# A change to a kernel

A Trainium2 kernel in raw Bass. Each change is traced through the code before it is run; then its result is given, and at the end why.

## The inputs

From the reference program:

~~~python
kernel_name = 'mk_gnn_resnorm_d4_gnn_r32_76b927'
~~~

The reference program's inputs, by name, type and shape:

~~~text
x: float32 [3125, 128]
src: int32 [100000]
dst: int32 [100000]
L0_gnn_W: float32 [128, 128]
L0_gnn_b: float32 [128]
L0_gnn_gamma: float32 [128]
L0_gnn_beta: float32 [128]
L1_gnn_We1: float32 [128, 128]
L1_gnn_be1: float32 [128]
L1_gnn_ln_g: float32 [128]
L1_gnn_ln_b: float32 [128]
L1_gnn_We2: float32 [128, 128]
L1_gnn_be2: float32 [128]
L1_gnn_Wg1: float32 [128, 512]
L1_gnn_as1: float32 [2, 256]
L1_gnn_ad1: float32 [2, 256]
L1_gnn_bg1: float32 [512]
L1_gnn_Ws1: float32 [128, 512]
L1_gnn_bs1: float32 [512]
L1_gnn_Wg2: float32 [512, 256]
L1_gnn_as2: float32 [2, 128]
L1_gnn_ad2: float32 [2, 128]
L1_gnn_bg2: float32 [256]
L1_gnn_Ws2: float32 [512, 256]
L1_gnn_bs2: float32 [256]
L1_gnn_Wd1: float32 [256, 128]
L1_gnn_bd1: float32 [128]
L1_gnn_Wd2: float32 [128, 128]
L1_gnn_bd2: float32 [128]
L2_gnn_W: float32 [128, 128]
L2_gnn_b: float32 [128]
L3_gnn_W1: float32 [128, 128]
L3_gnn_b1: float32 [128]
L3_gnn_W2: float32 [128, 128]
L3_gnn_b2: float32 [128]
~~~

## The kernel

This version passes the check below. Parts that the changes do not touch are left out, as marked.

~~~python
from contextlib import ExitStack, contextmanager
import concourse.bass as bass
from concourse import mybir
F32 = mybir.dt.float32
BF16 = mybir.dt.bfloat16
F16 = mybir.dt.float16
I32 = mybir.dt.int32
U8 = mybir.dt.uint8
ALU = mybir.AluOpType
ACT = mybir.ActivationFunctionType
AX = mybir.AxisListType.X
P = 128
NODES = 3125
EDGES = 100000
CH = 128
TILES = -(-NODES // P)
PADDED = TILES * P
LAST = NODES - (TILES - 1) * P
BANK = 512
BANKS = -(-NODES // BANK)
# ... lines 21 to 27 stand in the diff
EPS = 1e-5
class Kept:
    pass
def bank_width(b):
    return BANK if b < BANKS - 1 else LASTBANK
def make_constants(nc, k):
    step = k.sem("constants_step")
# ... lines 35 to 61 stand in the diff
    full = EDGES // P - (GROUPS - 1) * P
    tail = EDGES % P
    with nc.Block() as block:
        @block.sync
        def _(sp):
            for rows, edges in ((k.dst_rows, k.dst), (k.src_rows, k.src)):
                sp.dma_start(rows[:, 0:GROUPS - 1, :],
                             edges[0:whole].rearrange("(g p e) -> p g e", p=P, e=P)).then_inc(loaded, 16)
                sp.dma_start(rows[0:full, GROUPS - 1, :],
                             edges[whole:whole + full * P].rearrange("(p e) -> p e", e=P)).then_inc(loaded, 16)
                sp.dma_start(rows[full:full + 1, GROUPS - 1, 0:tail],
                             edges[whole + full * P:EDGES].rearrange("(p e) -> p e", p=1)).then_inc(loaded, 16)
            sp.wait_ge(loaded, 6 * 16)
def make_edge_tables(nc, k):
    step = k.sem("tables_step")
    turned = k.sem("tables_turned")
    dve_done = k.sem("tables_values")
    dst_flat = k.dst_rowsf[:, :, :]
    big = 1.0e6
# ... lines 81 to 101 stand in the diff
                nc.vector.tensor_scalar(k.cand_lo[:, :, g], k.cand_lo[:, :, g], k.chunk_number[:, g:g + 1],
                                        None, ALU.add).then_inc(step, 1)
            dve.wait_ge(step, 2 + 2 * GROUPS)
            nc.vector.tensor_reduce(k.range_part[:, 0, :], k.cand_lo[:, :, :], AX, ALU.min)
# ... lines 106 to 113 stand in the diff
            nc.vector.scalar_tensor_tensor(k.hi[:, :], k.lo[:, :], 1.0, k.hi[:, :], ALU.add,
                                           ALU.max).then_inc(step, 1)
            dve.wait_ge(step, base + 4)
            nc.vector.tensor_tensor(k.take[:, :], k.hi[:, :], k.lo[:, :], ALU.subtract).then_inc(step, 1)
            dve.wait_ge(step, base + 5)
            nc.vector.tensor_scalar(k.take[:, :], k.take[:, :], 1.0 / STEP, (STEP - 1) / (2 * STEP),
                                    ALU.mult, ALU.add).then_inc(step, 1)
            dve.wait_ge(step, base + 6)
            nc.vector.tensor_scalar(k.take[:, :], k.take[:, :], ROUND, None, ALU.add).then_inc(step, 1)
# ... lines 123 to 290 stand in the diff
    return row[:, :].unsqueeze(1).broadcast_to([P, TILES, row.shape[1]])
def along(col, width=CH):
    return col[:, :].unsqueeze(2).broadcast_to([P, TILES, width])
def load_inputs(nc, k):
    loaded = k.sem("inputs_loaded")
    cleared = k.sem("x_pad_cleared")
    with nc.Block() as block:
        @block.vector
        def _(dve):
            nc.vector.memset(k.x[:, TILES - 1, :], 0.0).then_inc(cleared, 1)
        @block.sync
        def _(sp):
            n = 0
            for tile, source in k.loads:
                sp.dma_start(tile, source, allow_slow_non_contiguous=True).then_inc(loaded, 16)
                n += 1
            sp.dma_start(k.x[:, 0:TILES - 1, :],
                         k.x_dram[0:(TILES - 1) * P, :].rearrange("(t p) c -> p t c", p=P)).then_inc(loaded, 16)
# ... lines 309 to 314 stand in the diff
    with nc.Block() as block:
        @block.tensor
        def _(pe):
            for b in range(BANKS):
# ... lines 319 to 321 left out
                last.then_inc(turned, 1)
        @block.scalar
        def _(act):
            for b in range(0, BANKS, 2):
                act.wait_ge(turned, b + 1)
                n = len(tiles[b]) * P
                nc.scalar.copy(out[:, b * BANK:b * BANK + n], k.ps[:, b, 0:n])
        @block.vector
        def _(dve):
            for b in range(1, BANKS, 2):
                dve.wait_ge(turned, b + 1)
                n = len(tiles[b]) * P
                nc.vector.tensor_copy(out[:, b * BANK:b * BANK + n], k.ps[:, b, 0:n])
def times_weights(nc, k, name, sources, finish):
    ready = k.sem(f"{name}_ready")
# ... lines 337 to 346 left out
def layer_norm(nc, k, name, rows, out, gain=None, bias=None):
    step = k.sem(f"{name}_norm_step")
    rooted = k.sem(f"{name}_norm_rooted")
    scaled = k.sem(f"{name}_norm_scaled")
    with nc.Block() as block:
        @block.vector
        def _(dve):
# ... lines 354 to 369 left out
            if gain is not None:
                dve.wait_ge(scaled, 1)
                nc.vector.tensor_tensor(out[:, :, 0:CH], out[:, :, 0:CH], over_tiles(gain), ALU.mult).then_inc(scaled, 1)
# ... lines 373 to 375 left out
        def _(act):
            act.wait_ge(step, 3)
            nc.scalar.activation(k.std[:, :], k.var[:, :], ACT.Sqrt).then_inc(rooted, 1)
# ... lines 379 to 399 stand in the diff
    with nc.Block() as block:
        @block.vector
        def _(dve):
            n = 0
            source = rows
            if scale is not None:
                nc.vector.tensor_tensor(rest[:, :, :], rows[:, :, 0:CH], along(scale), ALU.mult).then_inc(step, 1)
                n += 1
                source = rest
                dve.wait_ge(step, n)
            for i in range(3):
                nc.vector.tensor_copy(k.parts[i][:, :, :], source[:, :, 0:CH]).then_inc(step, 1)
                n += 1
                dve.wait_ge(step, n)
                if i < 2:
# ... lines 415 to 418 left out
                    source = rest
def sum_over_edges(nc, k, name, loops):
# ... lines 421 to 423 left out
    wide = k.counts_cast
    def in_pairs(eng, body):
        with eng.Fori(0, TILES // 2) as h:
            body(h * 2 + 1, 1)
            body(h * 2 + 2, 0)
# ... lines 429 to 433 left out
    with nc.Block() as block:
        @block.gpsimd
        def _(pool):
            nc.gpsimd.memset(k.aggT[:, NODES:PADDED], 0.0)
            nc.gpsimd.memset(k.scrap[:, 0:1], 0.0).then_inc(cast_free, 2)
        def caster(eng, copy, mine):
            def body(t, parity):
# ... lines 441 to 463 left out
        def _(pe):
            def tile(t, parity, cast_count, first=False):
                pe.wait_ge(cast[parity], cast_count)
                for i in range(3):
                    for b in range(BANKS):
                        w = bank_width(b)
                        last = nc.tensor.matmul(
                            k.ps[:, b, 0:w], k.parts[i][:, bass.ds(t, 1), :].rearrange("p t c -> p (t c)"),
                            wide[:, parity, b * BANK:b * BANK + w], start=(first and i == 0), stop=True,
                            skip_group_check=not (first and i == 0))
# ... lines 474 to 478 left out
            if loops:
                for t in range(TILES):
                    w = P if t < TILES - 1 else LAST
                    for i in range(3):
                        last = nc.tensor.matmul(k.ps2[:, t * P:t * P + w], k.parts[i][:, t, :],
                                                k.ident16[:, 0:w], start=False, stop=True,
                                                skip_group_check=True)
# ... lines 486 to 491 left out
def gcn_batch_norm_layer(nc, k):
# ... lines 493 to 497 left out
        def _(pe):
            nc.tensor.transpose(k.ps[:, 7, 0:P], k.w_l0[:, :], k.ident[:, :]).then_inc(weights_ready, 1)
        @block.scalar
        def _(act):
            act.wait_ge(weights_ready, 1)
            nc.scalar.copy(k.w_l0t[:, :], k.ps[:, 7, 0:P])
    r = k.rows_a
    r_step = k.sem("l0_relu_step")
    def finish(block, ready):
        @block.vector
        def _(dve):
            def body(tiles):
                for t in tiles:
                    last = nc.vector.scalar_tensor_tensor(r[:, t, :], k.ps2[:, t * P:(t + 1) * P],
                                                          k.dinv[:, t:t + 1], k.b_l0[:, :], ALU.mult, ALU.add)
                last.then_inc(r_step, 1)
            to_psum_ready(dve, ready, body)
        @block.scalar
        def _(act):
            act.wait_ge(r_step, BANKS)
            nc.scalar.activation(r[:, :, :], r[:, :, :], ACT.Relu)
    times_weights(nc, k, "l0", [(k.aggT, k.w_l0t[:, :])], finish)
    total = k.sem("l0_bn_total")
    step = k.sem("l0_bn_step")
# ... lines 522 to 531 left out
        def _(pe):
            sum_nodes(0, r)
            pe.wait_ge(step, 3)
            sum_nodes(1, squared)
# ... lines 536 to 557 left out
        def _(act):
            act.wait_ge(step, 4)
            nc.scalar.activation(k.bn_a[:, :], k.bn_b[:, :], ACT.Sqrt).then_inc(rooted, 1)
    layer_norm(nc, k, "l0", r, k.x)
def add_bias_rows(nc, k, name, sources, bias, out, residual=None, relu=False):
    step = k.sem(f"{name}_bias_step")
    def finish(block, ready):
        @block.vector
        def _(dve):
            for b in range(BANKS):
                lo, hi = 4 * b, min(4 * b + 4, TILES)
# ... lines 569 to 579 left out
        def _(act):
            nc.scalar.activation(rows[:, :, :], rows[:, :, :], ACT.Relu)
def load_attention(nc, k, slot, source, destination):
    loaded = k.sem(f"attention_loaded_{k.layer}")
# ... lines 584 to 586 left out
        def _(sp):
            for i, v in enumerate((source, destination)):
                sp.dma_start(slot[:, i * n:(i + 1) * n],
                             v.rearrange("h c -> (h c)").partition_broadcast(P)).then_inc(loaded, 16)
            sp.wait_ge(loaded, 32)
    scrap = slot[:, 2 * n:2 * n + 2048]
# ... lines 593 to 604 left out
def scale_sources(nc, k):
    step = k.sem(f"scale_step_{k.layer}")
    turned = k.sem(f"scale_turned_{k.layer}")
# ... lines 608 to 645 left out
    turned = k.sem(f"max_turned_{tag}")
    step = k.sem(f"max_step_{tag}")
# ... lines 648 to 688 left out
        def _(pe):
            pe.wait_ge(scanned, TILES + 1)
            for t in range(TILES):
                last = nc.tensor.transpose(k.ps2[:, t * P:(t + 1) * P], best[:, t * P:(t + 1) * P], k.ident[:, :])
            last.then_inc(turned, 1)
        @block.scalar
        def _(act):
            act.wait_ge(step, 11)
            nc.scalar.activation(k.own[:, :], k.own[:, :], ACT.Exp)
# ... lines 698 to 717 left out
        def _(act):
            for b in range(0, BANKS, 2):
                w = bank_width(b)
                act.wait_ge(spread, b + 1)
                nc.scalar.copy(out[:, b * BANK:b * BANK + w], k.ps[:, b, 0:w])
# ... lines 723 to 735 left out
    turned = k.sem(f"att_turned_{tag}")
    turned_free = k.sem(f"att_turned_free_{tag}")
    row_ready = k.sem(f"att_row_{tag}")
    step = k.sem(f"att_step_{tag}")
# ... lines 740 to 750 left out
        def _(pool):
            nc.gpsimd.memset(k.scrap[:, 0:1], 0.0).then_inc(weight_free, RING)
            nc.gpsimd.memset(k.scrap[:, 1:2], 0.0).then_inc(turned_free, 2)
# ... lines 754 to 829 left out
def elu_banks(nc, k, name, outputs, biases):
    ready = k.sem(f"{name}_ready")
# ... lines 832 to 836 left out
    with nc.Block() as block:
# ... lines 838 to 849 left out
        def _(dve):
            def first(n):
# ... lines 852 to 880 left out
def first_attention(nc, k):
    S = k.slots
# ... lines 883 to 892 left out
        def _(pool):
            nc.gpsimd.memset(h_rows[:, :, CH], 1.0)
    turn_rows(nc, k, "e_h", h_rows, h_chan)
    k.layer = "a"
    vectors, scrap = load_attention(nc, k, S[5], k.as1, k.ad1)
# ... lines 898 to 901 left out
        def _(pe):
            for t in range(TILES):
                last = nc.tensor.matmul(k.ps[:, 0, t * 4:t * 4 + 4], h_chan[:, t * P:(t + 1) * P],
                                        k.att_vec[:, 0, :], start=True, stop=True)
            last.then_inc(terms_ready, 1)
        @block.vector
        def _(dve):
            dve.wait_ge(terms_ready, 1)
            nc.vector.tensor_copy(k.terms[:, :, :], k.ps[:, 0, 0:TILES * 4].rearrange("p (t i) -> p t i", i=4))
            nc.vector.tensor_tensor(k.bias_a[:, :], k.b_g1[:, :], k.b_s1[:, :], ALU.add)
            nc.vector.tensor_tensor(k.bias_b[:, :], k.b_g2[:, :], k.b_s2[:, :], ALU.add)
    with nc.Block() as block:
        @block.vector
        def _(dve):
            nc.vector.tensor_scalar(k.bias_a_low[:, :], k.bias_a[:, :], -0.1, None, ALU.add)
# ... lines 917 to 930 left out
def second_attention(nc, k, h_chan, gathered):
    S = k.slots
# ... lines 933 to 935 left out
        def _(pool):
            for rows in h2:
                nc.gpsimd.memset(rows[:, NODES:PADDED], 0.0)
# ... lines 939 to 945 left out
        def _(sp):
            sp.dma_start(k.x_park, k.x[:, :, :]).then_inc(parked, 16)
            sp.wait_ge(parked, 16)
    vectors, scrap = load_attention(nc, k, S[7], k.as2, k.ad2)
# ... lines 950 to 952 left out
    ready = k.sem("g2_ready")
# ... lines 954 to 973 left out
        def _(act):
            for t in range(0, TILES, 2):
                act.wait_ge(ready, t + 1)
                nc.scalar.copy(features[0][:, t, 0:CH], k.ps[:, t % 6, 0:CH])
                nc.scalar.copy(features[1][:, t, 0:CH], k.ps[:, t % 6, CH:2 * CH]).then_inc(act_copied, 1)
# ... lines 979 to 987 left out
        def _(pool):
            for f in features:
                nc.gpsimd.memset(f[:, :, CH], 1.0)
# ... lines 991 to 1011 left out
    for head in range(2):
# ... lines 1013 to 1020 left out
        step = k.sem(f"elu_b{head}_step")
        exped = k.sem(f"elu_b{head}_exp")
        y, g, low = skips[head], k.dst_one_row, S[5]
        with nc.Block() as block:
# ... lines 1025 to 1036 left out
            def _(act, low=low, step=step, exped=exped):
                act.wait_ge(step, 2)
                nc.scalar.activation(low[:, 0:NODES], low[:, 0:NODES], ACT.Exp).then_inc(exped, 1)
# ... lines 1040 to 1042 left out
    with nc.Block() as block:
# ... lines 1044 to 1052 left out
        def _(dve):
# ... lines 1054 to 1059 left out
            dve.wait_ge(d_step, BANKS)
            nc.vector.scalar_tensor_tensor(y1[:, 0:NODES], y1[:, 0:NODES], 0.1, y1[:, 0:NODES], ALU.mult, ALU.max)
    fetched = k.sem("x_fetched")
    with nc.Block() as block:
        @block.sync
        def _(sp):
            sp.dma_start(k.x[:, :, :], k.x_park).then_inc(fetched, 16)
# ... lines 1067 to 1080 stand in the diff
    turn_rows(nc, k, "l2_x", k.x, k.slots[6])
    step = k.sem("l2_step")
    add_bias_rows(nc, k, "l2_own", [(k.slots[6], k.w_l2[:, :])], k.b_l2[:, :], k.rows_a)
    def finish(block, ready):
        @block.vector
        def _(dve):
            def body(tiles):
# ... lines 1088 to 1093 left out
            dve.wait_ge(step, BANKS)
# ... lines 1095 to 1097 left out
def gcn_layer(nc, k):
    split_rows(nc, k, "l3a", k.x, k.dinv, k.rows_a)
    sum_over_edges(nc, k, "l3a", True)
    step = k.sem("l3_step")
    def finish_first(block, ready):
        @block.vector
        def _(dve):
            def body(tiles):
                for t in tiles:
                    last = nc.vector.scalar_tensor_tensor(k.rows_b[:, t, :], k.ps2[:, t * P:(t + 1) * P],
                                                          k.dinv[:, t:t + 1], k.b_l3a[:, :], ALU.mult, ALU.add)
                last.then_inc(step, 1)
            to_psum_ready(dve, ready, body)
        @block.scalar
        def _(act):
            act.wait_ge(step, BANKS)
            nc.scalar.activation(k.rows_b[:, :, :], k.rows_b[:, :, :], ACT.Relu)
# ... lines 1115 to 1117 left out
    def finish_second(block, ready):
        @block.vector
        def _(dve):
            def body(tiles):
# ... lines 1122 to 1125 left out
            for b in range(BANKS):
                dve.wait_ge(ready, b + 1)
                body(range(4 * b, min(4 * b + 4, TILES)))
            dve.wait_ge(step, 2 * BANKS)
# ... lines 1130 to 1132 left out
def store_output(nc, k):
    stored = k.sem("output_stored")
    with nc.Block() as block:
        @block.sync
        def _(sp):
            sp.dma_start(k.out[0:(TILES - 1) * P, :].rearrange("(t p) c -> p t c", p=P),
                         k.x[:, 0:TILES - 1, :]).then_inc(stored, 16)
            sp.dma_start(k.out[(TILES - 1) * P:NODES, :], k.x[0:LAST, TILES - 1, :]).then_inc(stored, 16)
            sp.wait_ge(stored, 32)
def place(nc, ctx, k):
    def sb(name, shape, dt=F32):
        return ctx.enter_context(nc.sbuf_tensor(name, shape, dt))
    k.countsT = sb("countsT", [P, TILES, PADDED], U8)
    arena = sb("arena", [P, 8 * SLOT])
    k.slots = [arena[:, i * SLOT:(i + 1) * SLOT] for i in range(8)]
# ... lines 1148 to 1154 stand in the diff
    k.scrap = sb("scrap", [P, 4])
    k.deg, k.deg1, k.degm = (sb("deg", [P, TILES]), sb("deg1", [P, TILES]), sb("degm", [P, TILES]))
    k.droot, k.inv_deg, k.dinv = (sb("droot", [P, TILES]), sb("inv_deg", [P, TILES]), sb("dinv", [P, TILES]))
# ... lines 1158 to 1164 stand in the diff
    k.extremes, k.extreme, k.lowest = sb("extremes", [P, 4]), sb("extreme", [P, 4]), sb("lowest", [P, 2])
    k.extreme_col, k.extreme_diag = sb("extreme_col", [4, 1]), sb("extreme_diag", [4, 4])
    k.spread, k.inv_spread = sb("spread", [P, 2]), sb("inv_spread", [P, 2])
# ... lines 1168 to 1179 left out
    S = k.slots
# ... lines 1181 to 1188 left out
    late = [S[2][:, half + 1 + n * CH:half + 1 + (n + 1) * CH] for n in range(6)]
    k.w_l2, k.w_l3a, k.w_l3b, k.b_l2, k.b_l3a, k.b_l3b = late
    first = [S[6][:, n * CH:(n + 1) * CH] for n in range(7)]
    k.w_l0, k.w_l0t, k.b_l0, k.gamma_l0, k.beta_l0, k.bn_a, k.bn_b = first
    k.ring = arena[:, 5 * SLOT:5 * SLOT + RING * 13 * P].rearrange("p (r d) -> p r d", r=RING)
    k.att_rows = arena[:, 5 * SLOT:5 * SLOT + 13 * (CH + 1)].rearrange("p (t c) -> p t c", c=CH + 1)
    def row(name):
        return i[name].partition_broadcast(P)
# ... lines 1197 to 1204 stand in the diff
        (k.b_s1[:, :], cols("L1_gnn_bs1")),
        (k.w_g2[:, :, :], i["L1_gnn_Wg2"].rearrange("(q p) o -> p q o", p=P)), (k.b_g2[:, :], cols("L1_gnn_bg2")),
        (k.w_s2[:, :, :], i["L1_gnn_Ws2"].rearrange("(q p) o -> p q o", p=P)), (k.b_s2[:, :], cols("L1_gnn_bs2")),
# ... lines 1208 to 1213 stand in the diff
    def take(n, dt=F32, rows=P):
        words = n if dt in (F32, I32) else -(-n // 2)
        view = arena[0:rows, at[0]:at[0] + words]
        at[0] += words
# ... lines 1218 to 1243 stand in the diff
    def sem(name):
        held.append(nc.alloc_semaphore(name=name))
        return held[-1]
    k.sem = sem
# ... lines 1248 to 1250 left out
def graph_layers(nc, inputs, out):
    with ExitStack() as ctx:
# ... lines 1253 to 1256 left out
        with own_semaphores(nc, k):
            load_inputs(nc, k)
            make_constants(nc, k)
# ... lines 1260 to 1274 stand in the diff
_L1 = ("We1 be1 ln_g ln_b We2 be2 Wg1 as1 ad1 bg1 Ws1 bs1 Wg2 as2 ad2 bg2 Ws2 bs2 Wd1 bd1 Wd2 bd2").split()
_INS = (["x", "src", "dst"] + [f"L0_gnn_{n}" for n in ("W", "b", "gamma", "beta")]
# ... lines 1277 to 1293 left out
~~~

## The check

Each version is built for the chip and then run in the instruction-level simulator with its race detector on. The run must end, and the outputs must be finite and agree with the reference within bounds. A version can fail by a data race, a semaphore race, a deadlock, NaN or inf, wrong values, a read of memory that it has not written, or a refusal by the build. The simulator fills memory that was never written with NaN and refuses most reads of bytes that still belong to an earlier tile.

## Change 1, to the kernel above

~~~diff
--- before.py
+++ after.py
@@ -21,7 +21,12 @@
 LASTBANK = NODES - (BANKS - 1) * BANK
 CHUNKS = -(-EDGES // P)
 GROUPS = -(-CHUNKS // P)
-SHIFT = NODES // 2
+WINDOW = 32
+WAYS = P // WINDOW
+WINDOWS = -(-NODES // WINDOW)
+SPAN = (TILES // WAYS) * P + LAST
+BLOCKS = -(-SPAN // P)
+KEY = 4096
 STEP = 4
 ROUND = float(2 ** 23)
 SLOT = TILES * (CH + 1)
@@ -35,27 +40,29 @@
     with nc.Block() as block:
         @block.gpsimd
         def _(pool):
-            nc.gpsimd.iota(k.node_number[:, :], [[1, PADDED]], base=-SHIFT, channel_multiplier=0,
-                           allow_small_or_imprecise_dtypes=True)
-            nc.gpsimd.iota(k.chunk_number[:, :], [[P, GROUPS]], base=0, channel_multiplier=1,
-                           allow_small_or_imprecise_dtypes=True)
-            nc.gpsimd.iota(k.tile_start[:, :], [[P, TILES]], base=-SHIFT, channel_multiplier=0,
-                           allow_small_or_imprecise_dtypes=True)
             nc.gpsimd.memset(k.ones[:, :], 1.0).then_inc(step, 1)
             pool.wait_ge(step, 1)
             nc.gpsimd.affine_select(out=k.ident[:, :], in_=k.ones[:, :], compare_op=ALU.is_equal, fill=0.0,
                                     base=0, pattern=[[-1, P]], channel_multiplier=1).then_inc(step, 1)
-            nc.gpsimd.affine_select(out=k.before[:, :], in_=k.ones[0:TILES, 0:TILES + 1], compare_op=ALU.is_gt,
-                                    fill=0.0, base=0, pattern=[[1, TILES + 1]], channel_multiplier=-1)
-            pool.wait_ge(step, 2)
-            nc.gpsimd.tensor_copy(k.ident16[:, :], k.ident[:, :])
+            nc.gpsimd.affine_select(out=k.before[:, :], in_=k.ones[0:WINDOWS, 0:WINDOWS + 1], compare_op=ALU.is_gt,
+                                    fill=0.0, base=0, pattern=[[1, WINDOWS + 1]], channel_multiplier=-1)
+            nc.gpsimd.iota(k.chunk_number[:, :], [[P, GROUPS]], base=0, channel_multiplier=1,
+                           allow_small_or_imprecise_dtypes=True)
+            nc.gpsimd.iota(k.window_start[:, :], [[WINDOW, WINDOWS]], base=0, channel_multiplier=0,
+                           allow_small_or_imprecise_dtypes=True)
+            nc.gpsimd.iota(k.place_number[:, :], [[1, SPAN + SPAN % 2]], base=0, channel_multiplier=0,
+                           allow_small_or_imprecise_dtypes=True)
+            nc.gpsimd.iota(k.row_key[:, :, :], [[KEY, WAYS], [1, WINDOWS * WINDOW]], base=0, channel_multiplier=0,
+                           allow_small_or_imprecise_dtypes=True)
         @block.vector
         def _(dve):
             nc.vector.memset(k.dst_rows[:, GROUPS - 1, :], 4 * P * P)
             nc.vector.memset(k.src_rows[:, GROUPS - 1, :], -1)
             nc.vector.memset(k.zeros16[:, :], 0.0)
             nc.vector.memset(k.zeros[:, :], 0.0)
-            nc.vector.memset(k.counts_row[:, NODES:PADDED], 0.0)
+            dve.wait_ge(step, 2)
+            nc.vector.tensor_copy(k.ident16[:, :], k.ident[:, :])
+            nc.vector.tensor_reduce(k.fold[:, :], k.ident[:, :].rearrange("p (q m) -> p m q", q=WAYS), AX, ALU.add)
 def load_edges(nc, k):
     loaded = k.sem("edges_loaded")
     whole = (GROUPS - 1) * P * P
@@ -81,21 +88,29 @@
     with nc.Block() as block:
         @block.vector
         def _(dve):
-            nc.vector.tensor_scalar(k.dst_rowsf[:, :, :], k.dst_rows[:, :, :], float(-SHIFT), None,
+            nc.vector.tensor_copy(k.dst_rowsf[:, :, :], k.dst_rows[:, :, :]).then_inc(dve_done, 1)
+            nc.vector.tensor_scalar(k.place_high[:, :, :], k.src_rows[:, :, :], 9, 7, ALU.arith_shift_right,
+                                    ALU.logical_shift_left).then_inc(dve_done, 1)
+            nc.vector.tensor_scalar(k.way[:, :, :], k.src_rows[:, :, :], 7, WAYS - 1, ALU.arith_shift_right,
+                                    ALU.bitwise_and).then_inc(dve_done, 1)
+            dve.wait_ge(dve_done, 3)
+            nc.vector.tensor_scalar(k.src_rows[:, :, :], k.src_rows[:, :, :], P - 1, None,
+                                    ALU.bitwise_and).then_inc(dve_done, 1)
+            nc.vector.scalar_tensor_tensor(k.key_rowsf[:, :, :], k.way[:, :, :], float(KEY), k.dst_rowsf[:, :, :],
+                                           ALU.mult, ALU.add).then_inc(dve_done, 1)
+            dve.wait_ge(dve_done, 5)
+            nc.vector.tensor_tensor(k.src_rowsf[:, :, :], k.src_rows[:, :, :], k.place_high[:, :, :],
                                     ALU.add).then_inc(dve_done, 1)
-            nc.vector.tensor_scalar(k.src_rowsf[:, :, :], k.src_rows[:, :, :], float(-SHIFT), None,
-                                    ALU.add).then_inc(dve_done, 1)
-            dve.wait_ge(dve_done, 2)
             nc.vector.tensor_reduce(k.chunk_max[:, :], dst_flat, AX, ALU.max)
             nc.vector.tensor_reduce(k.chunk_min[:, :], dst_flat, AX, ALU.min).then_inc(step, 1)
-            nc.vector.tensor_scalar(k.tile_end[:, :], k.tile_start[:, :], float(P), None, ALU.add)
+            nc.vector.tensor_scalar(k.window_end[:, :], k.window_start[:, :], float(WINDOW), None, ALU.add)
             nc.vector.tensor_scalar(k.chunk_next[:, :], k.chunk_number[:, :], 1.0, None,
                                     ALU.add).then_inc(step, 1)
             dve.wait_ge(step, 2)
             for g in range(GROUPS):
-                nc.vector.tensor_scalar(k.cand_lo[:, :, g], k.tile_start[:, :], k.chunk_max[:, g:g + 1], big,
+                nc.vector.tensor_scalar(k.cand_lo[:, :, g], k.window_start[:, :], k.chunk_max[:, g:g + 1], big,
                                         ALU.is_gt, ALU.mult).then_inc(step, 1)
-                nc.vector.tensor_scalar(k.cand_hi[:, :, g], k.tile_end[:, :], k.chunk_min[:, g:g + 1],
+                nc.vector.tensor_scalar(k.cand_hi[:, :, g], k.window_end[:, :], k.chunk_min[:, g:g + 1],
                                         k.chunk_next[:, g:g + 1], ALU.is_gt, ALU.mult)
             dve.wait_ge(step, 2 + GROUPS)
             for g in range(GROUPS):
@@ -106,8 +121,8 @@
             nc.vector.tensor_reduce(k.range_part[:, 1, :], k.cand_hi[:, :, :], AX, ALU.max).then_inc(step, 1)
             base = 3 + 2 * GROUPS
             dve.wait_ge(turned, 2)
-            nc.vector.tensor_reduce(k.lo[:, :], k.ps[0:TILES, 4, 0:P], AX, ALU.min).then_inc(step, 1)
-            nc.vector.tensor_reduce(k.hi[:, :], k.ps[0:TILES, 5, 0:P], AX, ALU.max).then_inc(step, 1)
+            nc.vector.tensor_reduce(k.lo[:, :], k.ps[0:WINDOWS, 4, 0:P], AX, ALU.min).then_inc(step, 1)
+            nc.vector.tensor_reduce(k.hi[:, :], k.ps[0:WINDOWS, 5, 0:P], AX, ALU.max).then_inc(step, 1)
             dve.wait_ge(step, base + 2)
             nc.vector.tensor_scalar(k.lo[:, :], k.lo[:, :], float(CHUNKS - 2), None, ALU.min).then_inc(step, 1)
             dve.wait_ge(step, base + 3)
@@ -123,168 +138,121 @@
             dve.wait_ge(step, base + 7)
             nc.vector.tensor_scalar(k.take[:, :], k.take[:, :], -ROUND, float(STEP), ALU.add, ALU.mult).then_inc(step, 1)
             dve.wait_ge(turned, 3)
-            nc.vector.tensor_copy(k.dst_cols[:, :], k.ps2[:, 0:GROUPS * P])
+            nc.vector.tensor_copy(k.key_cols[:, :], k.ps2[:, 0:GROUPS * P])
             nc.vector.tensor_copy(k.src_cols[:, :], k.ps2[:, 2 * BANK:2 * BANK + GROUPS * P])
             dve.wait_ge(turned, 4)
-            nc.vector.tensor_copy(k.table[:, 0:TILES + 1], k.ps[0:1, 6, 0:TILES + 1])
-            nc.vector.tensor_copy(k.lo_row[:, :], k.ps[0:1, 7, 0:TILES]).then_inc(step, 1)
+            nc.vector.tensor_copy(k.table[:, 0:WINDOWS + 1], k.ps[0:1, 6, 0:WINDOWS + 1])
+            nc.vector.tensor_copy(k.lo_row[:, :], k.ps[0:1, 7, 0:WINDOWS]).then_inc(step, 1)
             dve.wait_ge(step, base + 9)
-            nc.vector.tensor_tensor(k.table[:, TILES + 1:2 * TILES + 1], k.lo_row[:, :], k.ps[0:1, 6, 0:TILES],
+            nc.vector.tensor_tensor(k.table[:, WINDOWS + 1:2 * WINDOWS + 1], k.lo_row[:, :], k.ps[0:1, 6, 0:WINDOWS],
                                     ALU.subtract)
         @block.tensor
         def _(pe):
+            pe.wait_ge(dve_done, 6)
             pe.wait_ge(step, 3 + 2 * GROUPS)
             for i in range(2):
-                nc.tensor.transpose(k.ps[0:TILES, 4 + i, 0:P], k.range_part[:, i, :],
+                nc.tensor.transpose(k.ps[0:WINDOWS, 4 + i, 0:P], k.range_part[:, i, :],
                                     k.ident[:, :]).then_inc(turned, 1)
-            for table, start in ((k.dst_rowsf, 0), (k.src_rowsf, 2 * BANK)):
+            for table, start in ((k.key_rowsf, 0), (k.src_rowsf, 2 * BANK)):
                 for g in range(GROUPS):
                     last = nc.tensor.transpose(k.ps2[:, start + g * P:start + g * P + P], table[:, g, :],
                                                k.ident[:, :])
             last.then_inc(turned, 1)
             pe.wait_ge(step, 3 + 2 * GROUPS + 8)
-            nc.tensor.matmul(k.ps[0:1, 6, 0:TILES + 1], k.take[:, :], k.before[:, :], start=True, stop=True)
-            nc.tensor.matmul(k.ps[0:1, 7, 0:TILES], k.lo[:, :], k.ident[0:TILES, 0:TILES],
+            nc.tensor.matmul(k.ps[0:1, 6, 0:WINDOWS + 1], k.take[:, :], k.before[:, :], start=True, stop=True)
+            nc.tensor.matmul(k.ps[0:1, 7, 0:WINDOWS], k.lo[:, :], k.ident[0:WINDOWS, 0:WINDOWS],
                              start=True, stop=True).then_inc(turned, 1)
-SPLIT_BANK = BANKS // 2
-PART_BANKS = (range(0, SPLIT_BANK), range(SPLIT_BANK, BANKS))
-PART_START = (0, SPLIT_BANK * BANK)
-PART_END = (SPLIT_BANK * BANK, NODES)
 def build_counts(nc, k):
     onehot_ready = k.sem("onehot_ready")
     onehot_free = k.sem("onehot_free")
-    acc_free = k.sem("acc_free")
     rows_ready = k.sem("rows_ready")
-    rows_stored = [k.sem(f"rows_stored{i}") for i in range(2)]
-    def ranges(eng, j):
-        first = eng.value_load(k.table[0:1, bass.ds(j, 1)], min_val=0, max_val=TILES * (GROUPS * P))
-        end = eng.value_load(k.table[0:1, bass.ds(j + 1, 1)], min_val=0, max_val=TILES * (GROUPS * P))
+    turn_ready = k.sem("turn_ready")
+    turn_free = k.sem("turn_free")
+    most = WINDOWS * GROUPS * P
+    def ranges(eng, w):
+        first = eng.value_load(k.table[0:1, bass.ds(w, 1)], min_val=0, max_val=most)
+        end = eng.value_load(k.table[0:1, bass.ds(w + 1, 1)], min_val=0, max_val=most)
         return first, end
+    def turned(parity):
+        return k.ps[:, 4 + parity, :].bitcast(BF16)
     with nc.Block() as block:
         @block.gpsimd
         def _(pool):
             nc.gpsimd.memset(k.scrap[:, 0:1], 0.0).then_inc(onehot_free, STEP)
-            nc.gpsimd.memset(k.scrap[:, 1:2], 0.0).then_inc(acc_free, BANKS)
-            nc.gpsimd.memset(k.scrap[:, 2:3], 0.0).then_inc(rows_stored[0], 16)
-            nc.gpsimd.memset(k.scrap[:, 3:4], 0.0).then_inc(rows_stored[1], 16)
-        @block.vector
-        def _(dve):
-            with dve.Fori(0, TILES) as j:
-                first, end = ranges(dve, j)
-                shift = dve.value_load(k.table[0:1, bass.ds(j + (TILES + 1), 1)],
-                                       min_val=-TILES * GROUPS * P, max_val=GROUPS * P)
-                for part, taken in enumerate((first, end)):
-                    a, z = PART_START[part], PART_END[part]
-                    z += (z - a) % 2
-                    with dve.Fori(first, end, STEP) as u:
-                        for b in range(STEP):
-                            chunk = nc.s_assert_within(
-                                u + shift + b, 0, GROUPS * P - 1,
-                                skip_runtime_bounds_check_because="ranges end at the last chunk, rounded up to STEP")
-                            dve.wait_ge(onehot_free, u + taken + (b + 1))
-                            nc.vector.tensor_scalar(k.onehot_dst[:, b, :], k.node_number[:, bass.ds(j * P, P)],
-                                                    k.dst_cols[:, bass.ds(chunk, 1)], None, ALU.is_equal)
-                            nc.vector.tensor_scalar(k.onehot_src[:, b, 0:z - a], k.node_number[:, a:z],
-                                                    k.src_cols[:, bass.ds(chunk, 1)], None,
-                                                    ALU.is_equal).then_inc(onehot_ready, 1)
-        @block.tensor
-        def _(pe):
-            with pe.Fori(0, TILES) as j:
-                first, end = ranges(pe, j)
-                for part, taken in enumerate((first, end)):
-                    for b in PART_BANKS[part]:
-                        w = bank_width(b)
-                        pe.wait_ge(acc_free, j * BANKS + (b + 1))
-                        nc.tensor.matmul(k.ps[:, b, 0:w], k.zeros16[:, :], k.node_number[:, 0:w],
-                                         start=True, stop=True)
-                    with pe.Fori(first, end, STEP) as u:
-                        for i in range(STEP):
-                            pe.wait_ge(onehot_ready, u + taken + (i + 1))
-                            for b in PART_BANKS[part]:
-                                w = bank_width(b)
-                                at = b * BANK - PART_START[part]
-                                last = nc.tensor.matmul(k.ps[:, b, 0:w], k.onehot_dst[:, i, :],
-                                                        k.onehot_src[:, i, at:at + w],
-                                                        start=False, stop=True, skip_group_check=True)
-                            last.then_inc(onehot_free, 1)
-        @block.scalar
-        def _(act):
-            with act.Fori(0, TILES) as j:
-                first, end = ranges(act, j)
-                for part, taken in enumerate((first, end)):
-                    act.wait_ge(onehot_free, end + taken + STEP)
-                    act.wait_ge(rows_stored[part], j * 16 + 16)
-                    for b in PART_BANKS[part]:
-                        w = bank_width(b)
-                        nc.scalar.activation(k.counts_row[:, b * BANK:b * BANK + w], k.ps[:, b, 0:w], ACT.Copy,
-                                             accum_out=k.deg_part[:, bass.ds(j * BANKS + b, 1)]).then_inc(acc_free, 1)
-        @block.sync
-        def _(sp):
-            with sp.Fori(0, TILES) as j:
-                for part in range(2):
-                    a, z = PART_START[part], PART_END[part]
-                    z = z if part == 0 else PADDED
-                    sp.wait_ge(acc_free, j * BANKS + (BANKS + PART_BANKS[part][-1] + 1))
-                    sp.dma_start(k.counts_dram[bass.ds(j * P, P), a:z],
-                                 k.counts_row[:, a:z]).then_inc(rows_stored[part], 16)
-            for part in range(2):
-                sp.wait_ge(rows_stored[part], 16 * (TILES + 1))
-TURNS = [(q, min(8, TILES - q)) for q in range(0, TILES, 8)]
-TURNS_ACT = TURNS[0:2]
-TURNS_DVE = TURNS[2:4]
-def turn_counts(nc, k):
-    row_loaded = [k.sem(f"turn_row{i}_loaded") for i in range(2)]
-    act_ready = k.sem("turn_act_ready")
-    dve_ready = k.sem("turn_dve_ready")
-    act_free = k.sem("turn_act_free")
-    dve_free = k.sem("turn_dve_free")
-    def banks(parity, n):
-        return k.ps[:, 4 * parity + n, :].bitcast(BF16)
-    with nc.Block() as block:
-        @block.gpsimd
-        def _(pool):
-            nc.gpsimd.memset(k.scrap[:, 0:1], 0.0).then_inc(act_free, 4)
-            nc.gpsimd.memset(k.scrap[:, 1:2], 0.0).then_inc(dve_free, 4)
-        def in_pairs(eng, body):
-            with eng.Fori(0, TILES - 1, 2) as j:
-                body(j, 0)
-                body(j + 1, 1)
-            body(TILES - 1, 0)
-        @block.sync
-        def _(sp):
-            def load(j, parity):
-                sp.wait_ge(dve_free, j * 2 + 2)
-                sp.dma_start(k.turn_rows[:, parity, :], k.counts_dram[bass.ds(j * P, P), :]).then_inc(
-                    row_loaded[parity], 16)
-            in_pairs(sp, load)
-        @block.tensor
-        def _(pe):
-            def turn(j, parity):
-                pe.wait_ge(row_loaded[parity], (j - parity) * 8 + 16)
-                for n, (q, m) in enumerate(TURNS):
-                    if n < 2:
-                        pe.wait_ge(act_free, j * 2 + (n + 1))
-                    else:
-                        pe.wait_ge(dve_free, j * 2 + (n - 1))
-                    for i in range(m):
-                        last = nc.tensor.transpose(banks(parity, n)[:, i * P:(i + 1) * P],
-                                                   k.turn_rows[:, parity, (q + i) * P:(q + i + 1) * P],
-                                                   k.ident16[:, :])
-                    last.then_inc(act_ready if n < 2 else dve_ready, 1)
-            in_pairs(pe, turn)
-        def copy_out(eng, copy, turns, first, ready, free):
-            def body(j, parity):
-                for n, (q, m) in enumerate(turns):
-                    eng.wait_ge(ready, j * 2 + (n + 1))
-                    copy(k.countsT[:, q:q + m, bass.ds(j * P, P)],
-                         banks(parity, first + n)[:, 0:m * P].rearrange("p (t d) -> p t d", d=P)).then_inc(free, 1)
-            in_pairs(eng, body)
-        @block.scalar
-        def _(act):
-            copy_out(act, nc.scalar.copy, TURNS_ACT, 0, act_ready, act_free)
-        @block.vector
-        def _(dve):
-            copy_out(dve, nc.vector.tensor_copy, TURNS_DVE, 2, dve_ready, dve_free)
+            nc.gpsimd.memset(k.scrap[:, 1:2], 0.0).then_inc(rows_ready, 2)
+            nc.gpsimd.memset(k.counts_row[:, :, SPAN:BLOCKS * P], 0.0).then_inc(turn_ready, 2)
+            nc.gpsimd.memset(k.scrap[:, 2:3], 0.0).then_inc(turn_free, 2)
+        @block.vector
+        def _(dve):
+            with dve.Fori(0, WINDOWS) as w:
+                first, end = ranges(dve, w)
+                shift = dve.value_load(k.table[0:1, bass.ds(w + (WINDOWS + 1), 1)], min_val=-most,
+                                       max_val=GROUPS * P)
+                with dve.Fori(first, end, STEP) as u:
+                    for b in range(STEP):
+                        chunk = nc.s_assert_within(
+                            u + shift + b, 0, GROUPS * P - 1,
+                            skip_runtime_bounds_check_because="ranges end at the last chunk, rounded up to STEP")
+                        dve.wait_ge(onehot_free, u + (b + 1))
+                        nc.vector.tensor_scalar(
+                            k.onehot_key[:, b, :].rearrange("p (q d) -> p q d", q=WAYS),
+                            k.row_key[:, :, bass.ds(w * WINDOW, WINDOW)], k.key_cols[:, bass.ds(chunk, 1)], None,
+                            ALU.is_equal)
+                        nc.vector.tensor_scalar(k.onehot_place[:, b, :], k.place_number[:, :],
+                                                k.src_cols[:, bass.ds(chunk, 1)], None,
+                                                ALU.is_equal).then_inc(onehot_ready, 1)
+        @block.tensor
+        def _(pe):
+            def accumulate(w, parity):
+                first, end = ranges(pe, w)
+                banks = [(k.ps[:, 2 * parity, :], 0, BANK), (k.ps[:, 2 * parity + 1, 0:SPAN - BANK], BANK, SPAN)]
+                pe.wait_ge(rows_ready, w + 1)
+                for bank, a, z in banks:
+                    nc.tensor.matmul(bank, k.zeros16[:, :], k.place_number[:, a:z], start=True, stop=True)
+                with pe.Fori(first, end, STEP) as u:
+                    for i in range(STEP):
+                        pe.wait_ge(onehot_ready, u + (i + 1))
+                        for bank, a, z in banks:
+                            last = nc.tensor.matmul(bank, k.onehot_key[:, i, :], k.onehot_place[:, i, a:z],
+                                                    start=False, stop=True, skip_group_check=True)
+                        last.then_inc(onehot_free, 1)
+            def turn(w, parity):
+                pe.wait_ge(rows_ready, w + 3)
+                pe.wait_ge(turn_free, w + 1)
+                for i in range(BLOCKS):
+                    last = nc.tensor.transpose(turned(parity)[:, i * P:(i + 1) * P],
+                                               k.counts_row[:, parity, i * P:(i + 1) * P], k.ident16[:, :])
+                last.then_inc(turn_ready, 1)
+            accumulate(0, 0)
+            with pe.Fori(0, (WINDOWS - 2) // 2) as h:
+                for i in range(2):
+                    accumulate(h * 2 + (i + 1), 1 - i)
+                    turn(h * 2 + i, i)
+            accumulate(WINDOWS - 1, 1)
+            turn(WINDOWS - 2, 0)
+            turn(WINDOWS - 1, 1)
+        @block.scalar
+        def _(act):
+            def copy_rows(w, parity):
+                first, end = ranges(act, w)
+                act.wait_ge(onehot_free, end + STEP)
+                act.wait_ge(turn_ready, w + 1)
+                nc.scalar.activation(k.counts_row[:, parity, 0:SPAN],
+                                     k.ps2[:, 2 * parity * BANK:2 * parity * BANK + SPAN], ACT.Copy,
+                                     accum_out=k.row_sums[:, bass.ds(w, 1)]).then_inc(rows_ready, 1)
+            def write_turned(w, parity):
+                act.wait_ge(turn_ready, w + 3)
+                nc.scalar.activation(k.countsT[:, :, bass.ds(w * WINDOW, WINDOW)],
+                                     turned(parity)[:, 0:TILES * WINDOW].rearrange("p (t d) -> p t d", d=WINDOW),
+                                     ACT.Copy).then_inc(turn_free, 1)
+            copy_rows(0, 0)
+            with act.Fori(0, (WINDOWS - 2) // 2) as h:
+                for i in range(2):
+                    copy_rows(h * 2 + (i + 1), 1 - i)
+                    write_turned(h * 2 + i, i)
+            copy_rows(WINDOWS - 1, 1)
+            write_turned(WINDOWS - 2, 0)
+            write_turned(WINDOWS - 1, 1)
 def node_rows(slot, width=CH):
     return slot[:, 0:TILES * width].rearrange("p (t c) -> p t c", c=width)
 def over_tiles(row):
@@ -309,6 +277,14 @@
             sp.wait_ge(cleared, 1)
             sp.dma_start(k.x[0:LAST, TILES - 1, :], k.x_dram[(TILES - 1) * P:NODES, :]).then_inc(loaded, 16)
             sp.wait_ge(loaded, 16 * (n + 2))
+def load_weights(nc, k, name, loads):
+    loaded = k.sem(f"{name}_loaded")
+    with nc.Block() as block:
+        @block.sync
+        def _(sp):
+            for tile, source in loads:
+                sp.dma_start(tile, source).then_inc(loaded, 16)
+            sp.wait_ge(loaded, 16 * len(loads))
 def turn_rows(nc, k, name, rows, out, padded=True):
     turned = k.sem(f"{name}_turned")
     tiles = [range(4 * b, min(4 * b + 4, TILES)) for b in range(BANKS)]
@@ -379,21 +355,36 @@
 def degrees(nc, k):
     step = k.sem("degree_step")
     rooted = k.sem("degree_rooted")
-    with nc.Block() as block:
-        @block.vector
-        def _(dve):
-            nc.vector.tensor_reduce(k.deg[:, :], k.deg_part[:, :].rearrange("p (t b) -> p t b", b=BANKS),
-                                    AX, ALU.add).then_inc(step, 1)
+    folded = k.sem("degree_folded")
+    per_tile = P // WINDOW
+    with nc.Block() as block:
+        @block.tensor
+        def _(pe):
+            for j in range(per_tile):
+                n = len(range(j, WINDOWS, per_tile))
+                last = nc.tensor.matmul(k.ps[j * WINDOW:(j + 1) * WINDOW, 0, 0:n], k.fold[:, :],
+                                        k.row_sums[:, j:WINDOWS:per_tile], start=True, stop=True)
+            last.then_inc(folded, 1)
+        @block.vector
+        def _(dve):
+            nc.vector.memset(k.deg[:, :], 0.0).then_inc(step, 1)
             dve.wait_ge(step, 1)
+            dve.wait_ge(folded, 1)
+            for j in range(per_tile):
+                n = len(range(j, WINDOWS, per_tile))
+                rows = slice(j * WINDOW, (j + 1) * WINDOW)
+                last = nc.vector.tensor_copy(k.deg[rows, 0:n], k.ps[rows, 0, 0:n])
+            last.then_inc(step, 1)
+            dve.wait_ge(step, 2)
             nc.vector.tensor_scalar(k.deg1[:, :], k.deg[:, :], 1.0, None, ALU.add).then_inc(step, 1)
             nc.vector.tensor_scalar(k.degm[:, :], k.deg[:, :], 1.0, None, ALU.max).then_inc(step, 1)
-            dve.wait_ge(step, 3)
+            dve.wait_ge(step, 4)
             nc.vector.reciprocal(k.inv_deg[:, :], k.degm[:, :])
             dve.wait_ge(rooted, 1)
             nc.vector.reciprocal(k.dinv[:, :], k.droot[:, :])
         @block.scalar
         def _(act):
-            act.wait_ge(step, 2)
+            act.wait_ge(step, 3)
             nc.scalar.activation(k.droot[:, :], k.deg1[:, :], ACT.Sqrt).then_inc(rooted, 1)
 def split_rows(nc, k, name, rows, scale, rest):
     step = k.sem(f"{name}_split")
@@ -1067,14 +1058,6 @@
             sp.wait_ge(fetched, 16)
     add_bias_rows(nc, k, "e_out", [(y1, k.w_d2[:, :])], k.b_d2[:, :], k.rows_a, residual=k.x)
     layer_norm(nc, k, "e_out", k.rows_a, k.x)
-def load_late_weights(nc, k):
-    loaded = k.sem("late_loaded")
-    with nc.Block() as block:
-        @block.sync
-        def _(sp):
-            for tile, source in k.late_loads:
-                sp.dma_start(tile, source).then_inc(loaded, 16)
-            sp.wait_ge(loaded, 16 * len(k.late_loads))
 def mean_layer(nc, k):
     split_rows(nc, k, "l2", k.x, None, k.rows_a)
     sum_over_edges(nc, k, "l2", False)
@@ -1148,7 +1131,6 @@
     k.psum = ctx.enter_context(nc.psum_tensor("ps", [P, 8, BANK], F32))
     k.ps = k.psum
     k.ps2 = k.psum[:, :, :].rearrange("p b c -> p (b c)")
-    k.counts_dram = nc.dram_tensor("counts_rows", (PADDED, PADDED), BF16, kind="Internal").ap()
     k.x_park = nc.dram_tensor("x_park", (P, TILES, CH), F32, kind="Internal").ap()
     k.ident, k.ones, k.zeros = sb("ident", [P, P]), sb("ones", [P, P]), sb("zeros", [P, P])
     k.ident16 = sb("ident16", [P, P], BF16)
@@ -1158,7 +1140,7 @@
     k.var, k.std, k.rstd = (sb("var", [P, TILES]), sb("std", [P, TILES]), sb("rstd", [P, TILES]))
     k.node_max, k.dst_one, k.dst_small = (sb("node_max", [P, TILES]), sb("dst_one", [P, TILES]), sb("dst_small", [P, TILES]))
     k.own, k.own_small, k.att_inv = (sb("own", [P, TILES]), sb("own_small", [P, TILES]), sb("att_inv", [P, TILES]))
-    k.deg_part = sb("deg_part", [P, TILES * BANKS])
+    k.row_sums, k.fold = sb("row_sums", [P, WINDOWS]), sb("fold", [P, WINDOW])
     k.stats, k.moments = sb("stats", [P, TILES, 6]), sb("moments", [P, TILES, 2])
     k.terms = sb("terms", [P, TILES, 4])
     k.src_small, k.src_unit = sb("src_small", [P, TILES, 2]), sb("src_unit", [P, TILES, 2])
@@ -1197,8 +1179,6 @@
     def cols(name):
         return i[name].rearrange("(o p) -> p o", p=P)
     k.loads = [
-        (k.w_l0, i["L0_gnn_W"]), (k.b_l0, row("L0_gnn_b")), (k.gamma_l0, row("L0_gnn_gamma")),
-        (k.beta_l0, row("L0_gnn_beta")),
         (k.w_e1[:, :], i["L1_gnn_We1"]), (k.b_e1[:, :], row("L1_gnn_be1")), (k.ln_g[:, :], row("L1_gnn_ln_g")),
         (k.ln_b[:, :], row("L1_gnn_ln_b")), (k.w_e2[:, :], i["L1_gnn_We2"]), (k.b_e2[:, :], row("L1_gnn_be2")),
         (k.w_g1[:, :], i["L1_gnn_Wg1"]), (k.b_g1[:, :], cols("L1_gnn_bg1")), (k.w_s1[:, :], i["L1_gnn_Ws1"]),
@@ -1208,6 +1188,8 @@
         (k.w_d1[:, :, :], i["L1_gnn_Wd1"].rearrange("(q p) o -> p q o", p=P)), (k.b_d1[:, :], cols("L1_gnn_bd1")),
         (k.w_d2[:, :], i["L1_gnn_Wd2"]), (k.b_d2[:, :], row("L1_gnn_bd2")),
     ]
+    k.first_loads = [(k.w_l0, i["L0_gnn_W"]), (k.b_l0, row("L0_gnn_b")), (k.gamma_l0, row("L0_gnn_gamma")),
+                     (k.beta_l0, row("L0_gnn_beta"))]
     k.late_loads = [(k.w_l2, i["L2_gnn_W"]), (k.w_l3a, i["L3_gnn_W1"]), (k.w_l3b, i["L3_gnn_W2"]),
                     (k.b_l2, row("L2_gnn_b")), (k.b_l3a, row("L3_gnn_b1")), (k.b_l3b, row("L3_gnn_b2"))]
     at = [SLOT]
@@ -1218,26 +1200,32 @@
         return view if dt == F32 else view.bitcast(dt)
     def groups(view):
         return view.rearrange("p (g e) -> p g e", e=P)
+    rows = at[0]
     k.dst_rows, k.src_rows = groups(take(GROUPS * P, I32)), groups(take(GROUPS * P, I32))
-    k.dst_rowsf, k.src_rowsf = groups(take(GROUPS * P)), groups(take(GROUPS * P))
-    k.dst_cols, k.src_cols = take(GROUPS * P), take(GROUPS * P)
-    k.node_number = take(PADDED, F16)
-    k.zeros16, k.counts_row = take(P, BF16), take(PADDED, BF16)
-    k.onehot_dst = take(STEP * P, BF16).rearrange("p (b e) -> p b e", b=STEP)
-    wide = PART_END[1] - PART_START[1] + 1
-    wide += -wide % 4
-    k.onehot_src = take(STEP * wide, BF16).rearrange("p (b e) -> p b e", b=STEP)
-    k.turn_rows = take(2 * PADDED, BF16).rearrange("p (b e) -> p b e", b=2)
-    k.cand_lo = take(GROUPS * TILES).rearrange("p (t g) -> p t g", g=GROUPS)
-    k.cand_hi = take(GROUPS * TILES).rearrange("p (t g) -> p t g", g=GROUPS)
-    k.range_part = take(2 * TILES).rearrange("p (i t) -> p i t", i=2)
+    k.dst_rowsf = groups(take(GROUPS * P))
+    k.way, k.place_high = groups(take(GROUPS * P, I32)), groups(take(GROUPS * P, I32))
+    k.key_rowsf, k.src_rowsf = k.way.bitcast(F32), k.place_high.bitcast(F32)
+    k.cand_lo = take(GROUPS * WINDOWS).rearrange("p (t g) -> p t g", g=GROUPS)
+    k.cand_hi = take(GROUPS * WINDOWS).rearrange("p (t g) -> p t g", g=GROUPS)
+    end = at[0]
+    at[0] = rows
+    even = SPAN + SPAN % 2
+    k.onehot_key = take(STEP * P, BF16).rearrange("p (b e) -> p b e", b=STEP)
+    k.onehot_place = take(STEP * even, BF16).rearrange("p (b e) -> p b e", b=STEP)
+    k.counts_row = take(2 * BLOCKS * P, BF16).rearrange("p (b e) -> p b e", b=2)
+    assert at[0] <= end
+    at[0] = end
+    k.key_cols, k.src_cols = take(GROUPS * P), take(GROUPS * P)
+    k.place_number, k.zeros16 = take(even, F16), take(P, BF16)
+    k.row_key = take(WAYS * WINDOWS * WINDOW).rearrange("p (q d) -> p q d", q=WAYS)
+    k.range_part = take(2 * WINDOWS).rearrange("p (i t) -> p i t", i=2)
     k.chunk_number, k.chunk_next = take(GROUPS), take(GROUPS)
     k.chunk_max, k.chunk_min = take(GROUPS), take(GROUPS)
-    k.tile_start, k.tile_end = take(TILES), take(TILES)
-    k.lo, k.hi, k.take = take(1, rows=TILES), take(1, rows=TILES), take(1, rows=TILES)
-    k.before = take(TILES + 1, rows=TILES)
-    k.table, k.lo_row = take(2 * TILES + 1, I32, 1), take(TILES, rows=1)
-    assert at[0] <= 6 * SLOT, at[0]
+    k.window_start, k.window_end = take(WINDOWS), take(WINDOWS)
+    k.lo, k.hi, k.take = take(1, rows=WINDOWS), take(1, rows=WINDOWS), take(1, rows=WINDOWS)
+    k.before = take(WINDOWS + 1, rows=WINDOWS)
+    k.table, k.lo_row = take(2 * WINDOWS + 1, I32, 1), take(WINDOWS, rows=1)
+    assert at[0] <= 8 * SLOT
 @contextmanager
 def own_semaphores(nc, k):
     held = []
@@ -1260,15 +1248,15 @@
             load_edges(nc, k)
             make_edge_tables(nc, k)
             build_counts(nc, k)
-            turn_counts(nc, k)
             degrees(nc, k)
+            load_weights(nc, k, "first", k.first_loads)
             gcn_batch_norm_layer(nc, k)
         with own_semaphores(nc, k):
             chan, gathered = first_attention(nc, k)
         with own_semaphores(nc, k):
             second_attention(nc, k, chan, gathered)
         with own_semaphores(nc, k):
-            load_late_weights(nc, k)
+            load_weights(nc, k, "late", k.late_loads)
             mean_layer(nc, k)
             gcn_layer(nc, k)
             store_output(nc, k)
~~~

### Trace

1. Hunks in order.
- Constants: NODES=3125, TILES=25, LAST=53, GROUPS=7, CHUNKS=782. New: WINDOWS=98, WAYS=4, SPAN=6*128+53=821, BLOCKS=7, KEY=4096.
- `make_constants`: iotas now fill `window_start`, `place_number` and `row_key`. `ident16` and `fold` move to VectorE. The `counts_row` memset goes.
- `make_edge_tables`: integer shifts build `way` and `place_high`, then `key_rowsf` and `src_rowsf`. Tables have 98 rows.
- `build_counts`: rewritten with banks 0-1/2-3 as accumulators and banks 4/5 for turning; `turn_counts` and its DRAM buffer go.
- `load_weights`: generalised, and loads of `w_l0` move after `degrees`.
- `degrees`: folds `row_sums` by matmul in bank 0.
- `place`: arena relaid, limit 8*SLOT.

2. `make_constants`. Pool raises `step` to 1 (ones), then 2 (ident). VectorE waits `dve.wait_ge(step, 2)` before reading `k.ident`. `fold[p,m]` sums `ident[p, q*32+m]` over q, which is 1 where p%32==m. Iotas into f16 reach 821, which f16 holds exactly. `row_key` reaches 12288+3135 in f32, exact.

3. Index algebra. For src 3124: high = (3124>>9)<<7 = 768, low = 52, place = 820 < 821, way = 24&3 = 0. Src 3071 (tile 23): place 640+127 = 767, way 3. Pad src -1: high -128, low 127, place -1, which matches nothing. Pad dst 65536 gives a key of at least 65536, above every `row_key`. No false match.

4. Ordering in the tables. Three instructions raise `dve_done` to 3; `dve.wait_ge(dve_done, 3)` precedes the in-place AND on `src_rows` and the key. Does writing `key_rowsf` over `way` corrupt it? Both are 4-byte elements at identical addresses, so each element replaces itself. The `src_rowsf` sum waits for 5. PE waits for 6 before transposing. The shifts stay on int32 in and out; the Trainium skill describes arithmetic right shifts, and raw-bit logical operations as exact.

5. Window ranges. `before` is [98,99] from `ones[0:98, 0:99]`, strictly above the diagonal, so `ps[0:1,6,0:99]` is the prefix sum. The lo cap of 780 with hi at most 782 gives a take of 4 and a last chunk of 783, below 896. Chunk 781 has 32 real edges; its maximum is 65536 and its minimum is real, so it remains a candidate. `take` is at least 4, since hi is at least lo+1.

6. Arena in words. Start 3225; rows 5*896 = 4480 and candidates 2*686 = 1372 give end = 9077. The overlay is 256+1644+896 = 2796, inside 5852. From 9077: columns 1792 → 10869, place 411 → 11280, zeros 64 → 11344, `row_key` 12544 → 23888, range 196 → 24084, chunks 28, windows 196 → 24308, lo/hi/take 3, before 99, table 197, lo_row 98 → 24705. The limit is 25800, leaving 1095 words (4380 bytes). The overlaid edge rows are dead once `make_edge_tables` ends. The new span crosses S[6]; its `first_loads` now run after `degrees`, which reads nothing in the arena (`row_sums`, `fold` and `deg` lie outside it). S[7] is reused by the second attention, and any other use at this stage is in omitted lines.

7. One-hot ring. Pool gives `onehot_free` 4. Chunk u, slot b waits for u+b+1; the previous user of slot b was chunk u-4+b, whose PE increment gives exactly u+b+1. The reader waits `onehot_ready` at u+i+1. The key instruction has no increment, but the place instruction behind it on VectorE's FIFO has one.

8. Accumulators. `accumulate(0,0)` needs `rows_ready` 1 and w=1 needs 2, both from Pool's 2. w=2 needs 3, the completion of `copy_rows(0)` on banks 0-1. ScalarE reads banks 0-1 only after `onehot_free` reaches end+4, while PE may be in banks 2-3. Bank widths are 512 and 309; ScalarE's read of 821 columns covers exactly those. Start-flag matmuls clear each bank, then every chunk adds.

9. Turning. `turn(w)` waits for `rows_ready` w+3, after copy w, and `turn_free` w+1. w=2 needs 3, thus `write_turned(0)`. `copy_rows(2)` waits `turn_ready` 3, thus turn 0 has read `counts_row` parity 0. Could Pool's pad memset race the transpose? `copy_rows(0)` waits for `turn_ready`, which first comes from that memset, and the transpose waits for the copy. Ordered.

10. Deadlock and parity. PE runs acc0, then acc1, turn0, acc2, turn1 and so on; ScalarE runs copy0, copy1, write0, copy2, write1. Each needs only earlier items. h ends at 47: acc96 and turn95, then acc97 (parity 1), turn96, turn97. Mixed incrementers do not race: PE's first `onehot_free`, and ScalarE's first `rows_ready` and `turn_free`, each follow Pool's grant.

11. Values. Turned column i*128+q*32+d equals 32*(4i+q)+d, so 800 columns read as (t d) are the right source tiles. Seven blocks of 128 bf16 take 1792 bytes, within one bank. Partitions past 52 of tile 24 receive zeros from the pad 821:896. All runs are even, so the bf16 transpose lands correctly.

12. Unwritten part. The last window writes `countsT` columns 3104:3136; 3136:3200 now have no writer. Are they read? `sum_over_edges` matmuls use `bank_width`, ending at 3125, and `aggT` pads are memset separately. The caster and attention reads are left out, so this stays an exposure, not a finding.

13. Degrees. Window 4t+j maps to rows 32j and column t; n is 25, 25, 24, 24, and the memset covers the rest. Outputs start at partitions 0/32/64/96, legal column tiles, one quadrant each of bank 0. `step` runs 1 memset, 2 copies, 3 deg1, 4 degm, matching the waits of 3 and 4.

14. Weighing. No printed line yields a race, a hang or a wrong count. The riskiest new access is ScalarE overwriting `counts_row` while PE turns it, closed by `act.wait_ge(turn_ready, w + 1)`. The residual risks are the unseen readers of `countsT` past 3136 and the builder's view of the shifts. The forecast is a pass.

Verdict before the run: it passes the check (chance of passing: 80 in 100).

### Result

The version passed the check.

## Why change 1 passed

A near version failed with a data race:

~~~text
RaceCondition: Single-core race (core 0)
WRITE(deg) without proper synchronization with prior op WRITE(deg) which is DVE instruction #2174, but this WRITE is only synchronized with DVE instructions through #2173.
Prior Instruction I-833 : DVE Memset out=[dt.float32@deg_set:[[25, 128], [1, 25]]] mode=Const constant=0  update:S[degree_step]++1
Current Instruction I-835 : DVE TensorCopy wait:S[degree_folded]>=1 out=[dt.float32@deg_set:[[25, 32], [1, 25]]] in=[dt.float32@ps_set:[[4096, 32], [1, 25]]] 
~~~

From that version to this one:

~~~diff
--- before.py
+++ after.py
@@ -369,4 +369,5 @@
         def _(dve):
             nc.vector.memset(k.deg[:, :], 0.0).then_inc(step, 1)
+            dve.wait_ge(step, 1)
             dve.wait_ge(folded, 1)
             for j in range(per_tile):
~~~

The version holds because the new degree code orders its two writers of `k.deg`. VectorE first runs `nc.vector.memset(k.deg[:, :], 0.0).then_inc(step, 1)` over all 128 partitions and 25 columns. Four `tensor_copy` instructions then overwrite 32 partitions each, with 25, 25, 24 and 24 columns. The wait `dve.wait_ge(folded, 1)` covers only the PE matmuls, and nothing in the PE block waits for the memset. The line that joins the two writes is `dve.wait_ge(step, 1)`.

The near version lacks exactly that line. Its message names the pair: I-833, the memset, which is DVE instruction #2174 and increments `degree_step`, and I-835, the first copy, of 32 by 25. I-835 waits only on `degree_folded` and is synchronised with DVE only through #2173, one short of the memset.

The deciding rule comes from the message: VectorE's queue order does not by itself order two overlapping writes; a wait that covers the earlier one, or an explicit drain, must stand between them. The Trainium skill's page on VectorE says that the drain after an instruction is not a data-visibility fence, and reports stale reads for a same-engine read after a write. It gives no measurement of a write after a write, so harm on a chip is not shown; a chip run is not run.

The trace in hindsight. The forecast was right. Step 13 should have decided it: it recounted `step` correctly as 1, 2, 3, 4 and noted that the memset covers the columns left over, but it checked only the waits of 3 and 4. It never asked what orders the memset before the copies, and did not name `dve.wait_ge(step, 1)`. Step 14 chose the `counts_row` reuse as the riskiest access; its line does close that one.

Step 1 says "`ident16` and `fold` move to VectorE"; only `ident16` moves, since `fold` is new in this change. Step 5's last chunk of 783 is the figure for `lo` at its cap of 780: with `lo` at 777 and `hi` at 782 the take rounds up to 8 and the last chunk is 784, still below 896. The other numbers recount correctly, the arena's 24705 of 25800 words included.

The pass settles, for build and simulator, the doubts about the shifts and about `countsT` columns past 3136. Step 12 rightly left the omitted readers open.

To carry over. When a change clears a buffer and then overwrites parts of it on the same VectorE queue, look for a wait that covers the clear, or an explicit drain, before the first overwrite; a wait on the data's producer does not cover it if nothing on the producer's side waits for the clear.
